# A change to a kernel

A Trainium2 kernel in raw Bass. Each change is traced through the code before it is run; then its result is given, and at the end why.

## The inputs

The reference program's inputs, by name, type and shape:

~~~text
x: float32 [6250, 512]
src: int32 [100000]
dst: int32 [100000]
L0_gnn_W1: float32 [512, 256]
L0_gnn_b1: float32 [256]
L0_gnn_W2: float32 [256, 512]
L0_gnn_b2: float32 [512]
L0_mix_kqv_w: float32 [512, 1536]
L0_mix_kqv_b: float32 [1536]
L0_mix_proj_w: float32 [512, 512]
L0_mix_proj_b: float32 [512]
L0_mix_n1_g: float32 [512]
L0_mix_n1_b: float32 [512]
L0_mix_n2_g: float32 [512]
L0_mix_n2_b: float32 [512]
L0_mix_mlp_w1: float32 [512, 512]
L0_mix_mlp_b1: float32 [512]
L0_mix_mlp_w2: float32 [512, 512]
L0_mix_mlp_b2: float32 [512]
L0_mix_w: float32 [256, 512]
L0_ffn_fc1_w: float32 [256, 512]
L0_ffn_fc1_b: float32 [256]
L0_ffn_fc2_w: float32 [256, 256]
L0_ffn_fc2_b: float32 [256]
~~~

## The kernel

This version passes the check below. Parts that the changes do not touch are left out, as marked.

~~~python
from contextlib import ExitStack
import numpy as np
import concourse.bass as bass
from concourse import mybir
F32, F32R, F16, BF16, I32 = (mybir.dt.float32, mybir.dt.float32r, mybir.dt.float16, mybir.dt.bfloat16,
                              mybir.dt.int32)
ALU, ACT = mybir.AluOpType, mybir.ActivationFunctionType
N, D, E = 6250, 512, 100000
P, NT = 125, 50
STEPS = NT // 2
HID, M, HL = 256, 256, 256
KC, KH = D // 128, HID // 128
RW = HID + 1
EDGE_ROWS, EDGE_COLS = P, E // P
COLS = 1024
PAIRS = E // 256 + NT
BP = 4
BATCHES = PAIRS // BP
RING = 3 * BP
# ... lines 20 to 45 left out
def pair_counts():
# ... lines 47 to 54 left out
    done = lambda v: start + sum(third[:v])
    assert done(len(third)) == PAIRS
    assert all(done(lag + u - 1) >= PAIRS - NT + 2 * u + 2 for u in range(STEPS))
    return turn, second, between, third, lag
def spread(count, parts):
    return [count * (i + 1) // parts - count * i // parts for i in range(parts)]
TURN, SECOND, BETWEEN, THIRD, LAG = pair_counts()
LAST = STEPS + LAG
# ... lines 63 to 71 stand in the diff
        self.j, self.s = u // 2, u % 2
        self.g = u + STEPS * max(0, phase - 1)
        self.n = self.g
        self.b, self.loads = self.n % 2, self.n // 2
def each_step(phase):
    return [Step(phase, u) for u in range(STEPS)]
def build_program(nc, d):
    ctx = ExitStack()
    with ctx:
# ... lines 81 to 85 left out
        def sem(name):
            counters.append(new_sem(name))
            return counters[-1]
# ... lines 89 to 92 left out
        ACC = sb("acc", NT * RW)
        STEP_WORDS, CONST_WORDS = 12736, 6600
        EDGE_WORDS, LATE_WORDS, ATT_WORDS = 2560, 2 * KC * (D + HID + M), 2 * KC * (2 * D + M)
        with ExitStack() as shared:
            WEIGHTS, STEP, CONST = (shared.enter_context(nc.sbuf_tensor("sb_" + name, [128, words], F32)) for name, words in (
# ... lines 98 to 102 left out
        XH, XL = sb("x_high", XT_WORDS), sb("x_low", XT_WORDS)
# ... lines 104 to 125 left out
        acc = ACC[:, :].rearrange("p (t f) -> p t f", f=RW)
# ... lines 127 to 151 left out
        gnn2_w, fc1e, fc2_w, hT3 = late(KH, D), late(2, HL), late(2, HL), late(2, KC, 2 * P)
# ... lines 153 to 161 left out
        ident = const(128)
        pmat = const(KH, D)
        b1_bc, bv_bc, bvp_bc, mb2_bc, b2_bc, fb2_bc = (
# ... lines 165 to 171 left out
        kqb, m1b, f1b, mean_w = const(2 * KC), const(KC), const(2), const(128)
# ... lines 173 to 177 left out
        stat6 = const(2, 6)
# ... lines 179 to 182 left out
        mvs, tiny, quiet, pool_tiny = const(2, 2), const(1), const(2), const(2)
        s1_ = carver(STEP)
        s1_(2, KC, 2 * P)
        xt = s1_(2, KC, 2 * P)
        xh, xl = (v[:, :].rearrange("p (s c r) -> p s c r", s=2, c=KC) for v in (XH, XL))
# ... lines 188 to 202 left out
        s3_ = carver(STEP)
        x3, y3, h3, gT3 = s3_(2, 2, D), s3_(2, 2, D), s3_(2, D), s3_(KC, 2 * P)
        z3 = x3
        z4 = [s3_(2, D) for _ in range(3)] + [v[:, s] for v in (x3, y3) for s in (0, 1)]
        z_of = lambda t: z4[SLOT[t.u]]
        accT, t4, xn4 = s3_(KH, 2 * P), s3_(D), s3_(D)
        ll, llT, gT4, dlt, quarter = s3_(HL), s3_(2, P), s3_(2, P), s3_(HL), s3_(HL)
        ve, rs, up, nm4, mv4 = s3_(2, 2), s3_(2, 2), s3_(2, 2), s3_(2, 2), s3_(2, 2, 2)
        nms = s3_(2)
        interp, fc1_t = (z4[h].rearrange("p a (b c) -> p (a b) c", c=HL) for h in (0, 1))
        bank = [ctx.enter_context(nc.psum_tensor(f"bank{i}", [128, 512], F32)) for i in range(6)]
# ... lines 214 to 219 stand in the diff
        table = nc.dram_tensor("hidden_rows", [N, HID], F32).ap()
        y_d = nc.dram_tensor("y_rows", [N, D], F32).ap()
        z_d = nc.dram_tensor("z_rows", [N, D], F32).ap()
# ... lines 223 to 225 left out
        all_engines = sem("phase_end")
        pair = lambda name: [sem(name + "0"), sem(name + "1")]
        e_in, c_in, proj_in, late_in, rows_in = (sem(n) for n in (
            "edges_in", "sort_consts_in", "proj_in", "late_in", "late_rows_in"))
        gnn_in, r_in, w_in, w2_in, v_in, iota_in = (new_sem(n) for n in (
            "r_weights_in", "norm_weights_in", "k_weights_in", "q_weights_in", "v_weights_in", "slot_numbers_in"))
# ... lines 232 to 238 stand in the diff
        split, k_mm, w_mm, w_ok, sq, ex, nx, v_mm, kpn_ok = (sem(n) for n in (
            "x_split", "kq_products", "kqw_products", "kqw_rows", "kq_squared", "exps",
            "square_sums", "v_products", "kp_scaled"))
        (h_rows, tr, h_t, feat, feat_c, r_up, r_ok, kadd, hk_mm, qn, qt, qtc,
         y_mm, y_read, zadd, z_ok, m_mm, hits, g_mm, g_add, x_high) = (sem(n) for n in (
# ... lines 244 to 246 left out
        r_high, r_low = sem("r_high_halves"), sem("r_low_halves")
        a_tr, a_t, a_mm = sem("acc_transposed"), sem("accT"), sem("w2_products")
        y_ok = pair("y_rows")
        with_b2, x1_ok, var_ok, rs_ok, llr, ll_tr, ll_t, f1, gl, f2, dl, xu, o_ok = (sem(n) for n in (
# ... lines 251 to 255 left out
        ev_fc = sem("fc_in")
        dve_self, pool_self = sem("dve_self"), sem("pool_self")
        dve_own = [sem(f"dve_own{i}") for i in range(4)]
# ... lines 259 to 268 left out
        def _(sp):
            def load_rows(t):
                sp.dma_start(x_in[0:P, t.b], x_d[:, t.u * 2:t.u * 2 + 2, :]).then_inc(x_ld[t.b], 16)
            def load_xt(t):
                sp.dma_start(xt[:, t.b].rearrange("p a b -> p (a b)"),
                             d["x_t"][:, t.u * (KC * 2 * P):(t.u + 1) * (KC * 2 * P)]).then_inc(xt_ld[t.b], 16)
# ... lines 275 to 284 left out
            for t, s in ((ident, "ident"), (iota_p, "iota_p"), (after_tile, "after_tile"), (part4, "part4")):
# ... lines 286 to 295 left out
            for t in each_step(1):
                sp.wait_ge(w_mm, t.g * 2 + 3)
# ... lines 298 to 305 left out
            for t in each_step(2):
                if t.u + 2 < STEPS:
                    sp.wait_ge(v_mm, t.u + 2)
                    load_xt(passes[t.n + 2])
                store_y(t)
            sp.wait_ge(v_mm, STEPS + 1)
# ... lines 312 to 321 left out
            def load_z(u):
                k = SLOT[u]
                if USE[u] > 0:
                    sp.wait_ge(o_st[k], 16 * USE[u] + 1)
                elif k < 3:
                    sp.wait_ge(ev("pe_fc1"), 1)
                else:
                    sp.wait_ge(zadd, STEPS + 1)
                    sp.wait_ge(h_rows, STEPS + 1)
                    z_stored(steps[STEPS - 2])
                    z_stored(steps[STEPS - 1])
                z_stored(steps[u])
                sp.dma_start(z4[k][0:P], rows(z_d)[:, u * 2:u * 2 + 2, :]).then_inc(z_ld[k], 16)
            def store_z(t):
                sp.wait_ge(z_ok, t.u + 2)
# ... lines 337 to 339 left out
            def late_io(v):
                a, b = v, v - LAG
                if 0 < a <= STEPS:
                    store_z(steps[a - 1])
                if 0 <= b + 2 < MORE_SLOTS:
                    load_z(b + 2)
                if MORE_SLOTS <= b + 4 < STEPS:
                    load_z(b + 4)
                if 0 < a and a + 1 < STEPS:
                    z_stored(steps[a - 1])
                    load_xd(steps[a + 1].j, steps[a + 1].s)
                if a + 2 < STEPS:
                    sp.wait_ge(zadd, a + 2)
# ... lines 353 to 362 stand in the diff
                load_xd(0, s)
                load_yd(0, s)
            for t, s in ((mb2_bc, "L0_mix_mlp_b2"), (b2_bc, "L0_gnn_b2")):
# ... lines 366 to 370 left out
            for k in range(7):
                sp.wait_ge(o_st[k], 16 * SLOT.count(k) + 1)
        @block.gpsimd
        def _(pool):
            blank = float(np.array((KEY_BASE + BLANK_TILE) << (SRC_BITS + 7) | 127 << DST_BITS, np.int32).view(np.float32))
            def loads(done, pairs):
# ... lines 377 to 382 left out
            for odd, value in ((0, blank), (1, -blank)):
                pool.memset(keys[0].rearrange("p (h c) -> p h c", c=2)[:, :, odd], value).then_inc(ev("blanks"), 1)
# ... lines 385 to 391 left out
            def pool_seq(inst):
                pool_n[0] += 1
                inst.then_inc(pool_self, 1)
# ... lines 395 to 406 left out
            def low_halves(t):
                pool.wait_ge(r_high, t.u + 2)
                high, low = parted_h[t.b][0:P, :, 0:HID], parted_h[t.b][0:P, :, HID:2 * HID]
                pool.tensor_tensor(low, acc[0:P, t.u * 2:t.u * 2 + 2, 0:HID], high, ALU.subtract).then_inc(r_low, 1)
# ... lines 411 to 422 left out
            def gathers(end):
                for n in range(issued[0], min(end, PAIRS)):
                    if n == 0:
                        pool.wait_ge(w_mm, STEPS * 2 + 1)
                    if n >= RING:
                        pool.wait_ge(g_mm, n - RING + 2)
                    for h in (0, 1):
                        pool.indirect_dma_start(
                            out=ring[:, n % RING * 2 + h, 0:HID], out_offset=None, in_=table,
                            in_offset=bass.IndirectOffsetOnAxis(ap=row_of[:, n, h:h + 1], axis=0)
                            ).then_inc(gathered[n % RING], 16)
                issued[0] = max(issued[0], min(end, PAIRS))
# ... lines 435 to 462 stand in the diff
            pe.wait_ge(ev("consts"), 1)
            def mean(bk, raw, n):
# ... lines 465 to 472 left out
            mean(BA, gnn1_raw, HID).then_inc(made("gnn1_mean")[0], 1)
# ... lines 474 to 517 left out
            bias_row(BC, v_raw).then_inc(made("v_raw")[0], 1)
            means("q", q_raw, folded_q, vb_q, wt, (BG, BH[:, 0:M], BH[:, M:2 * M]))
            pe.wait_ge(*made("v_gained"))
            mean(BC, v_raw, D).then_inc(made("v_mean")[0], 1)
# ... lines 522 to 527 left out
            def k_products(t, m):
                if m == 0:
                    pe.wait_ge(split, t.n + 2)
                pe.wait_ge(sq, t.g * 2 + 1)
                product((BA, BE)[m][0:P, :], t, m, w1_parts, WK, D).then_inc(k_mm, 1)
                pe.wait_ge(w_ok, t.g * 2 + 1)
                pe.wait_ge(r_up, t.u * 2 + 1)
                product((BB, BF)[m][0:P, :], t, m, w1_parts, WR, HID + M).then_inc(w_mm, 1)
# ... lines 536 to 543 left out
            def sort_part(u):
# ... lines 545 to 549 left out
                elif u == SORTED + 2:
                    pe.wait_ge(ev("past"), 1)
                    pe.matmul(BH[:, 0:PAIRS], ones_h[0:NT, :], past[0:NT, :], start=True, stop=True).then_inc(ev("pe_tiles"), 1)
# ... lines 553 to 560 left out
            def phase1(t, last):
# ... lines 562 to 569 left out
                pe.wait_ge(x_ld[t.b], t.loads * 16 + 17)
# ... lines 571 to 598 left out
            def groups(count):
                for n in range(group_at[0], group_at[0] + count):
                    if n % BP == 0:
                        pe.wait_ge(hits, n // BP + 2)
                    pe.wait_ge(gathered[n % RING], 32 * (n // RING + 1))
                    if n >= 2:
                        pe.wait_ge(g_add, n)
                    for h in (0, 1):
                        bk, one_hot, row = (BE, BH)[n % 2], hit[n // BP % 2][:, n % BP * 2 + h, :], ring_h[:, n % RING * 2 + h]
                        if h == 0:
                            pe.matmul(bk[0:P, 0:RW], one_hot, row[:, LOW_AND_ONE], start=True, stop=False)
                        mm = pe.matmul(bk[0:P, 0:HID], one_hot, row[:, HIGH], start=False, stop=False)
                        if h == 1:
                            mm = pe.matmul(bk[0:P, 0:RW], one_hot, row[:, LOW_AND_ONE], start=False, stop=True)
                    mm.then_inc(g_mm, 1)
                group_at[0] += count
            def phase2(t, last):
                banks, counts = (BC, BD), spread(SECOND[t.u], 8)
                for m in (0, 1):
# ... lines 618 to 625 left out
                    if m == 1:
                        mm.then_inc(v_mm, 1)
# ... lines 628 to 680 left out
            pe.wait_ge(g_add, group_at[0] + 1)
# ... lines 682 to 689 left out
            def transposes(t):
                pe.wait_ge(h_rows, t.g + 2)
                pe.wait_ge(h_t, t.g * 2 + 1)
                for bk, cs in ((BF, (0, 1)), (BG, (2, 3))):
                    for i, c in enumerate(cs):
                        for m in (0, 1):
                            last = pe.transpose(bk[:, i * 250 + m * P:i * 250 + m * P + P],
                                                h3[0:P, m, c * 128:(c + 1) * 128], ident[0:P, 0:P])
                    last.then_inc(tr, 1)
            def features(t, i):
                bk = (BA, BB)[i]
                pe.wait_ge(h_t, t.g * 2 + 3)
                pe.wait_ge(feat_c, t.g * 2 + i + 1)
                if i == 1:
                    pe.wait_ge(dl, max(1, t.u - LAG + 1))
                for c in (2 * i, 2 * i + 1):
                    for k in range(KC):
                        last = pe.matmul(bk[:, (c % 2) * 250:(c % 2) * 250 + 2 * P],
                                         mlp1_w[:, k, c * 128:(c + 1) * 128], hT3[:, t.s, k, :],
                                         start=k == 0, stop=k == KC - 1)
                last.then_inc(feat, 1)
            def mlp2(t, i):
                pe.wait_ge(feat_c, t.u * 2 + i + 2)
                for m in (0, 1):
                    for k in (2 * i, 2 * i + 1):
                        mm = pe.matmul((BC, BD)[m][0:P, :], gT3[:, k, m * P:(m + 1) * P], mlp2_w[:, k, :],
                                       start=k == 0, stop=k == KC - 1)
                if i == 1:
                    mm.then_inc(m_mm, 1)
            def tail_weights():
                pe.wait_ge(ev_fc, 33)
                for i in range(2):
                    for k in range(i, i + 3):
                        mm = pe.matmul(BC[:, i * HL:(i + 1) * HL], interp[:, k, i * 128:(i + 1) * 128], fc1_t[:, k, :],
                                       start=k == i, stop=k == i + 2)
# ... lines 725 to 736 stand in the diff
                pe.wait_ge(a_t, t.u + 2)
                for m in (0, 1):
# ... lines 739 to 744 stand in the diff
                pe.wait_ge(z_ok, min(STEPS, t.u + LAG) + 1)
                for c in (0, 1):
                    mm = pe.transpose(BC[:, c * P:(c + 1) * P], ll[0:P, c * 128:(c + 1) * 128], ident[0:P, 0:P])
                mm.then_inc(ll_tr, 1)
            def fc1(t):
                pe.wait_ge(ll_t, t.u + 2)
# ... lines 751 to 762 stand in the diff
            steps = each_step(0)
            transposes(steps[0])
# ... lines 765 to 804 stand in the diff
            act.wait_ge(ev("consts"), 1)
            def stats(t):
                act.wait_ge(x_ld[t.b], t.loads * 16 + 17)
# ... lines 808 to 812 left out
                act.activation(nmean[0:P, bass.ds(t.u * 2, 2)], sum_x[0:P, bass.ds(t.u * 2, 2)], ACT.Copy,
                               scale=-1.0 / D).then_inc(st_mean, 1)
# ... lines 815 to 819 left out
            def copy_hT(t, dst):
                for i, bk in ((0, BF), (1, BG)):
                    act.wait_ge(tr, t.g * 2 + i + 2)
                    act.copy(dst[:, t.s, 2 * i:2 * i + 2, :].rearrange("p a b -> p (a b)"), bk[:, 0:500]).then_inc(h_t, 1)
            def exps(t, banks, used):
# ... lines 825 to 829 left out
                act.activation(nxd[0:P, :], hsq[0:P, :], ACT.Copy, scale=-0.5).then_inc(nx, 1)
                act.wait_ge(nx, t.g + 2)
                used(t)
                for m in (0, 1):
                    act.wait_ge(w_ok, t.g * 2 + m + 2)
                    act.activation(kp[0:P, m], kw[0:P, m], ACT.Exp, bias=nxd[0:P, m:m + 1]).then_inc(ex, 1)
            def next_step(t):
                return Step(t.phase, t.u + 1)
            def high_parts(t, used, value):
                act.wait_ge(xt_ld[t.b], t.loads * 16 + 17)
                act.wait_ge(used, value + 1)
                act.copy(xh[:, t.b].bitcast(F32R), xt[:, t.b]).then_inc(x_high, 1)
# ... lines 842 to 844 left out
            for t in each_step(1):
# ... lines 846 to 848 left out
                exps(t, (BA, BE), lambda t: act.wait_ge(kadd, t.u + 1))
# ... lines 850 to 855 left out
                act.activation(acc[0:P, t.u * 2:t.u * 2 + 2, 0:HID], rt[0:P], ACT.Relu).then_inc(r_ok, 1)
                act.wait_ge(r_st[t.b], 16 * (t.u // 2) + 1)
                act.activation(parted_h[t.b][0:P, :, 0:HID], rt[0:P], ACT.Relu).then_inc(r_high, 1)
                if 0 < t.u < STEPS - 1:
                    stats(next_step(t))
                if t.u == SORTED + 5:
                    act.wait_ge(ev("rows_listed"), 1)
                    for raw, off, n in ((v_raw, WV, D), (q_raw, WQ, D), (folded_q, WQW, M)):
                        mm = act.copy(w2_parts[:, 0, :, off:off + n].bitcast(F32R), raw)
                    mm.then_inc(ev("qv_high"), 1)
            def phase2(t, last):
                exps(t, (BA, BG), lambda t: act.wait_ge(qn, t.u + 1))
# ... lines 868 to 873 stand in the diff
            act.activation(tmp_a[0:P, :], mv[0:P, :, 1], ACT.Sqrt, bias=eps_c[0:P, 1:2]).then_inc(ev("a_s3"), 1)
            act.wait_ge(ev("v_s3"), 1)
            def norm_rows(t):
                act.wait_ge(y_ld[t.s], t.j * 16 + 17)
                act.wait_ge(tr, t.g * 2 + 1)
                for m in (0, 1):
                    last = act.activation(h3[0:P, m], y3[0:P, t.s, m], ACT.Identity,
                                          scale=s12[0:P, t.u * 2 + m:t.u * 2 + m + 1], bias=nm12[0:P, t.u * 2 + m:t.u * 2 + m + 1])
                last.then_inc(h_rows, 1)
            def gelus(t, i):
                act.wait_ge(feat, t.g * 2 + i + 2)
                for c in (2 * i, 2 * i + 1):
                    mm = act.activation(gT3[:, c, :], (BA, BB)[i][:, (c % 2) * 250:(c % 2) * 250 + 250], ACT.Gelu,
                                        bias=m1b[:, c:c + 1])
                mm.then_inc(feat_c, 1)
# ... lines 889 to 895 stand in the diff
                act.copy(llT.rearrange("p a b -> p (a b)"), BC[:, 0:2 * P]).then_inc(ll_t, 1)
            def tail_gelus(t):
# ... lines 898 to 917 stand in the diff
            norm_rows(steps[0])
            copy_hT(steps[0], hT3)
            for v in range(LAST):
                a, b = v, v - LAG
# ... lines 922 to 927 left out
                    gelus(steps[a], 0)
                if 0 <= b < STEPS:
# ... lines 930 to 947 stand in the diff
            n_self = [0]
            def seq(inst):
                n_self[0] += 1
                inst.then_inc(dve_self, 1)
                dve.wait_ge(dve_self, n_self[0] + 1)
# ... lines 953 to 974 left out
            def sort_op(inst):
                sort_n[0] += 1
                inst.then_inc(sort_ok, 1)
# ... lines 978 to 1031 left out
            def low_parts(t):
                dve.wait_ge(x_high, t.n + 2)
                dve.tensor_tensor(xl[:, t.b].bitcast(F32R), xt[:, t.b], xh[:, t.b], ALU.subtract).then_inc(split, 1)
# ... lines 1035 to 1106 left out
            class Chain:
                def __init__(self, s, per):
                    self.sem, self.per = s, per
                def start(self, t):
                    self.t, self.n = t, 0
                def __call__(self, inst):
                    self.n += 1
                    inst.then_inc(self.sem, 1)
                def wait(self):
# ... lines 1116 to 1138 stand in the diff
                    last_keys = sorted_keys.bitcast(I32).rearrange("p (q c) -> p q c", c=256)[:, :, 255]
                    ts(last_bits, last_keys, SRC_BITS + 7, ALU.logical_shift_right)
                    ts(last_tile, last_bits, float(KEY_BASE), ALU.subtract)
                    dve.tensor_tensor(within, last_tile.unsqueeze(2).to_broadcast([128, 4, NT]),
                                      iota_p[:, 0:NT].unsqueeze(1).to_broadcast([128, 4, NT]), ALU.is_le
# ... lines 1144 to 1149 left out
                elif u == SORTED + 1:
# ... lines 1151 to 1153 left out
                    dve.tensor_scalar(past[0:NT, :], iota_g[0:NT, :], end_g[0:NT, 0:1], None, ALU.is_ge).then_inc(ev("past"), 1)
# ... lines 1155 to 1177 left out
            for t in each_step(1):
# ... lines 1179 to 1185 left out
                for m in (0, 1):
                    kqw_rows(t, m, (BB, BF)[m][0:P, HID:HID + M], bkw_bc, m + 1)
                    dve.wait_ge(r_high, t.u + 1)
                    dve.scalar_tensor_tensor(out=rt[0:P, m], in0=(BB, BF)[m][0:P, 0:HID], scalar=s1[0:P, t.u * 2 + m:t.u * 2 + m + 1],
                                             in1=b1_bc[0:P, :], op0=ALU.mult, op1=ALU.add).then_inc(r_up, 1)
# ... lines 1191 to 1193 left out
                dve.tensor_tensor(kps[0:P], kps[0:P], kp[0:P], ALU.add).then_inc(kadd, 1)
# ... lines 1195 to 1203 left out
            def add_groups(count):
                for n in range(added[0], added[0] + count):
                    if n % BP == 0:
                        _, here = nc.values_load_multi_w_load_instructions(
                            pair_off[0:1, n:n + BP], engines=[mybir.EngineType.DVE], min_val=0, max_val=(NT - 1) * RW,
                            skip_runtime_bounds_check_because="the offsets are clamped where they are written")
                        offs.update(zip(range(n, n + BP), here))
                    dve.wait_ge(g_mm, n + 2)
                    if n > 0:
                        dve.wait_ge(g_add, n + 1)
                    dst = ACC[0:P, bass.ds(offs[n], RW)]
                    dve.tensor_tensor(dst, dst, (BE, BH)[n % 2][0:P, 0:RW], ALU.add).then_inc(g_add, 1)
                    if n % BP == BP - 1 and n // BP + 2 < BATCHES:
                        one_hots(n // BP + 2)
                added[0] += count
            dve.wait_ge(w_mm, STEPS * 2 + 1)
# ... lines 1220 to 1228 left out
            add_groups(TURN // 2)
            dve.wait_ge(ev("qv_high"), 1)
            for raw, off, n in ((v_raw, WV, D), (q_raw, WQ, D), (folded_q, WQW, M)):
                mm = dve.tensor_tensor(w2_parts[:, 1, :, off:off + n].bitcast(F32R), raw, w2_parts[:, 0, :, off:off + n],
                                       ALU.subtract)
# ... lines 1234 to 1240 stand in the diff
                own.wait()
                own(dve.tensor_scalar(tiny[0:1, 0:1], stat6[0:1, 0, 0:1], 1.0, None, ALU.mult))
                for m in (0, 1):
# ... lines 1244 to 1250 stand in the diff
            dve.wait_ge(ev("pe_kptv"), 1)
            for i, bk in ((0, BC), (1, BD)):
                dve.tensor_copy(kptv[:, 2 * i:2 * i + 2, :].rearrange("p a b -> p (a b)"), bk[:, :])
            dve.drain().then_inc(ev("kptv"), 1)
            q_rows(Step(2, 0))
# ... lines 1256 to 1260 left out
            def phase2(t, more, last):
                counts = spread(SECOND[t.u], 8)
# ... lines 1263 to 1267 left out
                own2.wait()
                own2(dve.tensor_scalar(den[0:P, :], den[0:P, :], 256.0 * EPS_ATTN, None, ALU.add))
                own2.wait()
                own2(dve.reciprocal(rden[0:P, :], den[0:P, :]))
                own2.wait()
                own2(dve.tensor_tensor(rden[0:P, :], rden[0:P, :], sinv12[0:P, bass.ds(t.u * 2, 2)], ALU.mult))
                own2.wait()
                dve.wait_ge(qt, t.u + 1)
                for m in (0, 1):
                    mm = dve.tensor_scalar(kpn[0:P, m], kp[0:P, m], rden[0:P, m:m + 1], None, ALU.mult)
                mm.then_inc(qn, 1)
# ... lines 1279 to 1287 stand in the diff
                dve.wait_ge(y_st[t.s], t.j * 16 + 1)
                for m, bk in enumerate((BC, BD)):
                    dve.wait_ge(y_mm, t.u * 2 + m + 2)
                    dve.scalar_tensor_tensor(out=y_out[0:P, t.s, m], in0=bk[0:P, :], scalar=s12[0:P, bass.ds(t.u * 2 + m, 1)],
                                             in1=bvp_bc[0:P, :], op0=ALU.mult, op1=ALU.add).then_inc(y_read, 1)
                    add_groups(counts[6 + m])
                dve.wait_ge(y_read, t.u * 2 + 3)
                row_stats(y_out[0:P, t.s], t, own2).then_inc(y_ok[t.s], 1)
# ... lines 1296 to 1312 left out
            own3, own4 = Chain(dve_own[2], 1), Chain(dve_own[3], 8)
            dve.wait_ge(rows_in, 7 * 16 + 1)
            seq(dve.tensor_scalar(fb2_bc[:, :], fb2_bc[:, :], 0.5, None, ALU.mult))
            def skip_rows(t):
# ... lines 1317 to 1319 left out
                dve.tensor_tensor(z3[0:P, t.s], x3[0:P, t.s], y3[0:P, t.s], ALU.add).then_inc(zadd, 1)
# ... lines 1321 to 1323 left out
            def z_rows(t):
                own3.wait()
                dve.wait_ge(m_mm, t.u + 2)
                for m, bk in ((0, BC), (1, BD)):
                    mm = dve.tensor_tensor(z3[0:P, t.s, m], z3[0:P, t.s, m], bk[0:P, :], ALU.add)
                mm.then_inc(z_ok, 1)
            def add_b2(t):
                dve.wait_ge(z_ld[SLOT[t.u]], 16 * USE[t.u] + 17)
                dve.wait_ge(g_add, PAIRS - NT + 2 * t.u + 2 + 1)
                z = z_of(t)
                for m in (0, 1):
                    mm = dve.scalar_tensor_tensor(out=z[0:P, m], in0=b2_bc[0:P, :], scalar=acc[0:P, t.u * 2 + m, HID:RW],
                                                  in1=z[0:P, m], op0=ALU.mult, op1=ALU.add)
                mm.then_inc(with_b2, 1)
# ... lines 1338 to 1354 stand in the diff
                    mm = dve.bn_aggr(mv4[0:P, t.s, m, :], stat6[0:P, m, :])
                own4(mm)
                own4.wait()
                dve.tensor_scalar(ve[0:P, t.s], mv4[0:P, t.s, :, 1], EPS1, None, ALU.add).then_inc(var_ok, 1)
            def ll_rows(t):
                z = z_of(t)
# ... lines 1361 to 1371 stand in the diff
                dve.wait_ge(ll_tr, t.u + 1)
                dve.scalar_tensor_tensor(out=ll[0:P], in0=cols[:, :, 0], scalar=nms[0:P, t.s:t.s + 1], in1=cols[:, :, 1],
                                         op0=ALU.add, op1=ALU.add).then_inc(llr, 1)
                dve.wait_ge(llr, t.u + 2)
                own4(dve.scalar_tensor_tensor(out=quarter[0:P], in0=ll[0:P], scalar=-0.25, in1=fb2_bc[0:P, :],
                                              op0=ALU.mult, op1=ALU.add))
# ... lines 1378 to 1389 stand in the diff
                    o = z_of(t)[0:P, m].rearrange("p (c m) -> p c m", m=2)
                    mm = dve.tensor_tensor(o, o, dlt[0:P].unsqueeze(2).to_broadcast([P, HL, 2]), ALU.add)
                mm.then_inc(o_ok, 1)
            steps = each_step(0)
# ... lines 1394 to 1414 stand in the diff
    "L0_mix_proj_b": (D,), "L0_mix_n1_g": (D,), "L0_mix_n1_b": (D,), "L0_mix_n2_g": (D,), "L0_mix_n2_b": (D,),
    "L0_mix_mlp_w1": (D, D), "L0_mix_mlp_b1": (D,), "L0_mix_mlp_w2": (D, D), "L0_mix_mlp_b2": (D,),
    "L0_ffn_fc1_b": (HL,), "L0_ffn_fc2_b": (HL,),
# ... lines 1418 to 1453 left out
~~~

## The check

Each version is built for the chip and then run in the instruction-level simulator with its race detector on. The run must end, and the outputs must be finite and agree with the reference within bounds. A version can fail by a data race, a semaphore race, a deadlock, NaN or inf, wrong values, a read of memory that it has not written, or a refusal by the build. The simulator fills memory that was never written with NaN and refuses most reads of bytes that still belong to an earlier tile. The race detector takes semaphore waits and drains, with what follows from them, as order. Queue order serves between TensorE's matmuls and transposes, except in the row-tile case below; on another engine it does not order a compute instruction's write after an earlier compute instruction's read, whatever the distance. It also counts as data races, when nothing orders them, two engines on one PSUM bank and 32-partition quadrant, reads included; two matmuls from different row tiles of one tiling mode into one bank and quadrant; and two Pool instructions in which different Q7 cores both read or both write the same 16 partitions, the cores being counted from each operand's start partition. A wait on an engine's compute instruction covers its earlier compute instructions. Most reads of SBUF or PSUM bytes last written under another tensor's name are refused, padding included.

## Change 1, to the kernel above

~~~diff
--- before.py
+++ after.py
@@ -63,9 +63,8 @@
 MORE_SLOTS = STEPS + 5 - LAG
 SLOT = [u % 3 if u < MORE_SLOTS else (3 + u - MORE_SLOTS) % 7 for u in range(STEPS)]
 USE = [SLOT[:u].count(SLOT[u]) for u in range(STEPS)]
-GATHERED = next(v for v in range(LAST) if TURN + sum(SECOND) + BETWEEN + sum(THIRD[:v]) + RING >= PAIRS)
-BY_POOL = GATHERED + 2 - LAG
-assert MORE_SLOTS >= 4 and BY_POOL > MORE_SLOTS
+IN_BANKS = STEPS - LAG + 1
+assert MORE_SLOTS >= 4 and IN_BANKS >= 1
 class Step:
     def __init__(self, phase, u):
         self.phase, self.u = phase, u
@@ -214,6 +213,14 @@
         BA, BB, BC, BD, BE, BF = bank
         turn_bank = ctx.enter_context(nc.psum_tensor("turn_bank", [128, COLS], F32))
         BG, BH = turn_bank[:, 0:512], turn_bank[:, 512:1024]
+        def x1_of(t, m):
+            if t.u < IN_BANKS:
+                return z_of(t)[0:P, m]
+            return ((BF, BG), (BA, BD))[t.u % 2][m][0:P, :]
+        def sums_bank(t):
+            return BF if t.u <= IN_BANKS else BB
+        def fc1_out(t):
+            return BD if t.u + LAG < STEPS else BC[:, 2 * P:4 * P]
         def rows(t):
             return t.rearrange("(p t) f -> p t f", t=NT)
         x_d, out_d = rows(d["x"]), rows(d["out"])
@@ -232,7 +239,7 @@
         x_ld, xt_ld, x3_ld, y_ld = (pair(n) for n in ("x_in", "xT_in", "x3_in", "y_in"))
         r_st, y_st, z_st = (pair(n) for n in ("r_stored", "y_stored", "z_stored"))
         z_ld, o_st = ([sem(f"{n}{k}") for k in range(7)] for n in ("z_in", "out_stored"))
-        pool_b2, pool_o, b2_rows = sem("z_with_b2_by_pool"), sem("out_rows_by_pool"), sem("b2_rows")
+        up_ok = sem("x1_up")
         gathered = [new_sem(f"gathered{k}") for k in range(RING)]
         st_sum, st_mean, st_sq, scaled = (sem(n) for n in ("stat_sums", "stat_means", "stat_squares", "row_scales"))
         sort_ok, sort_tr = sem("sort_exchanges"), sem("keys_transposed")
@@ -353,10 +360,7 @@
                     sp.wait_ge(h_rows, a + 2)
                     load_yd(steps[a + 2].j, steps[a + 2].s)
                 if 0 <= b < STEPS:
-                    if b < BY_POOL:
-                        sp.wait_ge(o_ok, b + 2)
-                    else:
-                        sp.wait_ge(pool_o, b - BY_POOL + 2)
+                    sp.wait_ge(o_ok, b + 2)
                     sp.dma_start(out_d[:, b * 2:b * 2 + 2, :], z4[SLOT[b]][0:P]).then_inc(o_st[SLOT[b]], 16)
             steps = each_step(0)
             for s in (0, 1):
@@ -435,28 +439,12 @@
             def roots(t):
                 pool.wait_ge(var_ok, t.u + 2)
                 pool.tensor_tensor(rs[0:P, t.s], ve[0:P, t.s], neg_half[0:P, :], ALU.pow).then_inc(rs_ok, 1)
-            def out_rows(t):
-                pool.wait_ge(dl, t.u + 2)
-                pool.wait_ge(xu, t.u + 2)
-                for m in (0, 1):
-                    o = z_of(t)[0:P, m].rearrange("p (c m) -> p c m", m=2)
-                    mm = pool.tensor_tensor(o, o, dlt[0:P].unsqueeze(2).to_broadcast([P, HL, 2]), ALU.add)
-                mm.then_inc(pool_o, 1)
-            def add_b2(t):
-                pool.wait_ge(z_ld[SLOT[t.u]], 16 * USE[t.u] + 17)
-                pool.wait_ge(b2_rows, t.u - BY_POOL + 2)
-                z = z_of(t)[0:P]
-                pool.tensor_tensor(z, z, h3[0:P], ALU.add).then_inc(pool_b2, 1)
             steps = each_step(0)
             for v in range(LAST):
                 gathers(TURN + sum(SECOND) + BETWEEN + sum(THIRD[:v]) + RING)
                 b = v - LAG
                 if 0 <= b + 1 < STEPS:
                     roots(steps[b + 1])
-                if BY_POOL <= b < STEPS:
-                    out_rows(steps[b])
-                if BY_POOL <= b + 2 < STEPS:
-                    add_b2(steps[b + 2])
         @block.tensor
         def _(pe):
             pe.wait_ge(ev("counters_set"), 1)
@@ -725,12 +713,15 @@
                 mm.then_inc(ev("pe_fc1"), 1)
                 pe.wait_ge(ev("a_fc1"), 1)
             def acc_transposes(t):
-                pe.wait_ge(h_t, min(2 * STEPS, (t.u + LAG) * 2) + 1)
-                pe.wait_ge(x1_ok, t.u + 1)
+                if t.u <= IN_BANKS:
+                    pe.wait_ge(h_t, min(2 * STEPS, (t.u + LAG) * 2) + 1)
+                    pe.wait_ge(x1_ok, t.u + 1)
+                else:
+                    pe.wait_ge(dl, t.u - 1)
                 pe.wait_ge(g_add, PAIRS - NT + 2 * t.u + 2 + 1)
                 for c in range(KH):
                     for m in (0, 1):
-                        mm = pe.transpose(BF[:, c * 250 + m * P:c * 250 + (m + 1) * P],
+                        mm = pe.transpose(sums_bank(t)[:, c * 250 + m * P:c * 250 + (m + 1) * P],
                                           acc[0:P, t.u * 2 + m, c * 128:(c + 1) * 128], ident[0:P, 0:P])
                 mm.then_inc(a_tr, 1)
             def w2_products(t):
@@ -739,6 +730,23 @@
                     for c in range(KH):
                         mm = pe.matmul((BF, BG)[m][0:P, :], accT[:, c, m * P:(m + 1) * P], gnn2_w[:, c, :],
                                        start=c == 0, stop=c == KH - 1)
+                mm.then_inc(a_mm, 1)
+            def x1_opened(t, m):
+                pe.wait_ge(with_b2, t.u + 2)
+                pe.wait_ge(xu, t.u)
+                pe.wait_ge(llr, t.u)
+                if t.u < IN_BANKS + 2:
+                    pe.wait_ge(h_t, 2 * STEPS + 1)
+                    pe.wait_ge(x1_ok, IN_BANKS + 1)
+                    pe.wait_ge(feat_c, 2 * STEPS + 1)
+                    pe.wait_ge(z_ok, STEPS + 1)
+                pe.matmul(x1_of(t, m), ident[0:P, 0:P], z_of(t)[0:P, m], start=True, stop=False)
+            def x1_products(t):
+                pe.wait_ge(a_t, t.u + 2)
+                for m in (0, 1):
+                    for c in range(KH):
+                        mm = pe.matmul(x1_of(t, m), accT[:, c, m * P:(m + 1) * P], gnn2_w[:, c, :],
+                                       start=False, stop=c == KH - 1)
                 mm.then_inc(a_mm, 1)
             def ll_transposes(t):
                 pe.wait_ge(llr, t.u + 2)
@@ -751,12 +759,14 @@
                 pe.wait_ge(gl, t.u + 1)
                 for h in (0, 1):
                     for i in (0, 1):
-                        mm = pe.matmul(BD[:, h * P:(h + 1) * P], fc1e[:, i, h * 128:(h + 1) * 128], llT[:, i, :],
+                        mm = pe.matmul(fc1_out(t)[:, h * P:(h + 1) * P], fc1e[:, i, h * 128:(h + 1) * 128], llT[:, i, :],
                                        start=i == 0, stop=i == 1)
                 mm.then_inc(f1, 1)
             def fc2(t):
                 pe.wait_ge(gl, t.u + 2)
                 pe.wait_ge(dl, t.u + 1)
+                if t.u + LAG >= STEPS:
+                    pe.wait_ge(a_t, min(STEPS, t.u + 3) + 1)
                 for c in (0, 1):
                     mm = pe.matmul(BB[0:P, 0:HL], gT4[:, c, :], fc2_w[:, c, :], start=c == 0, stop=c == 1)
                 mm.then_inc(f2, 1)
@@ -765,40 +775,55 @@
             for v in range(LAST):
                 a, b = v, v - LAG
                 counts = spread(THIRD[v], 4)
-                if 0 <= b + 1 < STEPS and a < STEPS:
-                    acc_transposes(steps[b + 1])
                 if a < STEPS:
+                    if 0 <= b + 1:
+                        acc_transposes(steps[b + 1])
                     features(steps[a], 0)
                     groups(counts[0])
-                if 0 <= b + 1 < STEPS:
-                    w2_products(steps[b + 1])
-                if a >= STEPS:
-                    groups(counts[0] + counts[1])
-                if 0 <= b < STEPS:
-                    ll_transposes(steps[b])
-                if a < STEPS:
+                    if 0 <= b + 1:
+                        w2_products(steps[b + 1])
+                    if 0 <= b:
+                        ll_transposes(steps[b])
                     features(steps[a], 1)
-                if 0 <= b < STEPS:
-                    fc1(steps[b])
-                if a < STEPS:
+                    if 0 <= b:
+                        fc1(steps[b])
                     groups(counts[1])
                     pe.wait_ge(z_ok, a + 1)
                     if a == 2:
                         tail_weights()
-                    if b >= 0:
+                    if 0 <= b:
                         pe.wait_ge(gl, b + 2)
                     mlp2(steps[a], 0)
-                groups(counts[2])
-                if 0 <= b < STEPS:
+                    groups(counts[2])
+                    if 0 <= b:
+                        fc2(steps[b])
+                    mlp2(steps[a], 1)
+                    if a + 1 < STEPS:
+                        pe.wait_ge(x1_ok, max(0, b + 2) + 1)
+                        transposes(steps[a + 1])
+                    groups(counts[3])
+                    if a + 1 == STEPS:
+                        acc_transposes(steps[b + 2])
+                else:
+                    more = b + 2 < STEPS
+                    if a == STEPS:
+                        for m in (0, 1):
+                            x1_opened(steps[b + 1], m)
+                        x1_products(steps[b + 1])
+                    ll_transposes(steps[b])
+                    if more:
+                        acc_transposes(steps[b + 2])
+                        x1_opened(steps[b + 2], 0)
+                    groups(counts[0])
+                    fc1(steps[b])
+                    if more:
+                        x1_opened(steps[b + 2], 1)
+                    groups(counts[1])
                     fc2(steps[b])
-                if a < STEPS:
-                    mlp2(steps[a], 1)
-                if a + 1 < STEPS:
-                    pe.wait_ge(x1_ok, max(0, b + 2) + 1)
-                    transposes(steps[a + 1])
-                groups(counts[3])
-                if a + 1 >= STEPS and b + 2 < STEPS:
-                    acc_transposes(steps[b + 2])
+                    groups(counts[2])
+                    if more:
+                        x1_products(steps[b + 2])
+                    groups(counts[3])
         @block.scalar
         def _(act):
             act.wait_ge(ev("counters_set"), 1)
@@ -868,6 +893,10 @@
                 act.wait_ge(qt, t.u + 2)
                 act.wait_ge(y_mm, t.u * 2 + 1)
                 act.copy(qpT.rearrange("p a b -> p (a b)"), BF[:, 0:500]).then_inc(qtc, 1)
+                if t.u + 2 < STEPS:
+                    high_parts(Step(2, t.u + 2), v_mm, t.u + 1)
+            for u in (0, 1):
+                high_parts(Step(2, u), w_mm, STEPS * 2)
             for t in each_step(2):
                 phase2(t, t.u == STEPS - 1)
             phase_end(act, 1)
@@ -889,7 +918,7 @@
             def copy_accT(t):
                 act.wait_ge(a_tr, t.u + 2)
                 act.wait_ge(a_mm, t.u + 1)
-                act.copy(accT.rearrange("p a b -> p (a b)"), BF[:, 0:500]).then_inc(a_t, 1)
+                act.copy(accT.rearrange("p a b -> p (a b)"), sums_bank(t)[:, 0:500]).then_inc(a_t, 1)
             def copy_llT(t):
                 act.wait_ge(ll_tr, t.u + 2)
                 act.wait_ge(f1, t.u + 1)
@@ -898,20 +927,15 @@
                 act.wait_ge(f1, t.u + 2)
                 act.wait_ge(f2, t.u + 1)
                 for h in (0, 1):
-                    mm = act.activation(gT4[:, h, :], BD[:, h * P:(h + 1) * P], ACT.Gelu, bias=f1b[:, h:h + 1])
+                    mm = act.activation(gT4[:, h, :], fc1_out(t)[:, h * P:(h + 1) * P], ACT.Gelu, bias=f1b[:, h:h + 1])
                 mm.then_inc(gl, 1)
-            def counted_b2(t):
-                act.wait_ge(g_add, PAIRS - NT + 2 * t.u + 2 + 1)
-                act.wait_ge(tr, STEPS * 2 + 1)
-                act.wait_ge(pool_b2, t.u - BY_POOL + 1)
-                for m in (0, 1):
-                    mm = act.activation(h3[0:P, m], b2_bc[0:P, :], ACT.Copy, scale=acc[0:P, t.u * 2 + m, HID:RW])
-                mm.then_inc(b2_rows, 1)
             def scaled_rows(t):
-                act.wait_ge(llr, t.u + 2)
+                act.wait_ge(up_ok, t.u + 2)
+                if t.u < IN_BANKS:
+                    act.wait_ge(llr, t.u + 2)
                 z = z_of(t)
                 for m in (0, 1):
-                    mm = act.activation(z[0:P, m], z[0:P, m], ACT.Identity, scale=up[0:P, t.s, m:m + 1],
+                    mm = act.activation(z[0:P, m], x1_of(t, m), ACT.Identity, scale=up[0:P, t.s, m:m + 1],
                                         bias=nm4[0:P, t.s, m:m + 1])
                 mm.then_inc(xu, 1)
             steps = each_step(0)
@@ -930,18 +954,21 @@
                     copy_llT(steps[b])
                 if a < STEPS:
                     gelus(steps[a], 1)
+                elif b + 2 < STEPS:
+                    copy_accT(steps[b + 2])
                 if 0 <= b < STEPS:
                     tail_gelus(steps[b])
+                if 0 <= b < IN_BANKS:
                     scaled_rows(steps[b])
                 if a == 2:
                     act.wait_ge(ev("pe_fc1"), 1)
                     act.activation(fc1e.rearrange("p a b -> p (a b)"), BC[:, :], ACT.Copy, scale=0.5).then_inc(ev("a_fc1"), 1)
                 if a + 1 < STEPS:
                     copy_hT(steps[a + 1], hT3)
-                elif b + 2 < STEPS:
+                elif a + 1 == STEPS:
                     copy_accT(steps[b + 2])
-                    if b + 2 >= BY_POOL:
-                        counted_b2(steps[b + 2])
+                if a >= STEPS and b + 1 < STEPS:
+                    scaled_rows(steps[b + 1])
         @block.vector
         def _(dve):
             dve.wait_ge(ev("counters_set"), 1)
@@ -1116,23 +1143,12 @@
                     dve.wait_ge(self.sem, self.t.u * self.per + self.n + 1)
             def next_step(t):
                 return Step(t.phase, t.u + 1)
-            def split_x(t, used, value, own):
-                dve.wait_ge(xt_ld[t.b], t.loads * 16 + 17)
-                dve.wait_ge(used, value + 1)
-                own(dve.tensor_copy(xh[:, t.b].bitcast(F32R), xt[:, t.b]))
-                own.wait()
-                dve.tensor_tensor(xl[:, t.b].bitcast(F32R), xt[:, t.b], xh[:, t.b], ALU.subtract).then_inc(split, 1)
             def kqw_rows(t, m, bk, row, ready):
                 dve.wait_ge(w_mm, t.g * 2 + ready + 1)
                 dve.wait_ge(ex, t.g * 2 + 1)
                 dve.scalar_tensor_tensor(out=kw[0:P, m], in0=bk, scalar=s12[0:P, t.u * 2 + m:t.u * 2 + m + 1],
                                          in1=row[0:P, :], op0=ALU.mult, op1=ALU.add).then_inc(w_ok, 1)
             own1 = Chain(dve_own[0], 1)
-            class Once:
-                def __call__(self, inst):
-                    seq(inst)
-                def wait(self):
-                    pass
             def rank_part(u):
                 if u == SORTED:
                     dve.wait_ge(sort_ok, sort_n[0] + 1)
@@ -1234,7 +1250,7 @@
             seq(mm)
             dve.drain().then_inc(ev("qv_split"), 1)
             for u in (0, 1):
-                split_x(Step(2, u), w_mm, STEPS * 2, Once())
+                low_parts(Step(2, u))
             def row_stats(rows_sb, t, own):
                 for m in (0, 1):
                     own(dve.bn_stats(stat6[0:P, m, :], rows_sb[:, m, :]))
@@ -1244,7 +1260,7 @@
                     own(dve.bn_aggr(mvs[0:P, m, :], stat6[0:P, m, :]))
                 own.wait()
                 return dve.tensor_copy(mv[0:P, bass.ds(t.u * 2, 2), :], mvs[0:P])
-            own2 = Chain(dve_own[1], 11)
+            own2 = Chain(dve_own[1], 10)
             def q_rows(t):
                 for m in (0, 1):
                     kqw_rows(t, m, BB[0:P, m * M:(m + 1) * M], bqw_bc, 2)
@@ -1279,9 +1295,7 @@
                 add_groups(counts[0] + counts[1])
                 add_groups(counts[2] + counts[3] + counts[4])
                 if more:
-                    split_x(Step(2, t.u + 2), v_mm, t.u + 1, own2)
-                else:
-                    own2(dve.memset(quiet[0:1, last:last + 1], 0.0))
+                    low_parts(Step(2, t.u + 2))
                 if not last:
                     q_rows(next_step(t))
                 add_groups(counts[5])
@@ -1338,17 +1352,15 @@
             def x1_rows(t):
                 own4.start(t)
                 z = z_of(t)
-                if t.u < BY_POOL:
+                dve.wait_ge(a_mm, t.u + 2)
+                if t.u < IN_BANKS:
                     dve.wait_ge(with_b2, t.u + 2)
-                else:
-                    dve.wait_ge(pool_b2, t.u - BY_POOL + 2)
-                dve.wait_ge(a_mm, t.u + 2)
-                for m in (0, 1):
-                    mm = dve.tensor_tensor(z[0:P, m], z[0:P, m], (BF, BG)[m][0:P, :], ALU.add)
-                mm.then_inc(x1_ok, 1)
-                dve.wait_ge(x1_ok, t.u + 2)
-                for m in (0, 1):
-                    own4(dve.bn_stats(stat6[0:P, m, :], z[0:P, m]))
+                    for m in (0, 1):
+                        mm = dve.tensor_tensor(z[0:P, m], z[0:P, m], (BF, BG)[m][0:P, :], ALU.add)
+                    mm.then_inc(x1_ok, 1)
+                    dve.wait_ge(x1_ok, t.u + 2)
+                for m in (0, 1):
+                    own4(dve.bn_stats(stat6[0:P, m, :], x1_of(t, m)))
                 own4.wait()
                 own4(dve.tensor_scalar(tiny[0:1, 0:1], stat6[0:1, 0, 0:1], 1.0, None, ALU.mult))
                 for m in (0, 1):
@@ -1361,11 +1373,11 @@
                 dve.wait_ge(rs_ok, t.u + 2)
                 own4(dve.scalar_tensor_tensor(out=nm4[0:P, t.s], in0=mv4[0:P, t.s, :, 0], scalar=-1.0, in1=rs[0:P, t.s],
                                               op0=ALU.mult, op1=ALU.mult))
-                dve.tensor_scalar(up[0:P, t.s], rs[0:P, t.s], 1.0, None, ALU.add)
-                own4(dve.tensor_scalar(xn4[0:P], z[0:P, 1], rs[0:P, t.s, 1:2], None, ALU.mult))
+                dve.tensor_scalar(up[0:P, t.s], rs[0:P, t.s], 1.0, None, ALU.add).then_inc(up_ok, 1)
+                own4(dve.tensor_scalar(xn4[0:P], x1_of(t, 1), rs[0:P, t.s, 1:2], None, ALU.mult))
                 own4.wait()
                 dve.tensor_scalar(nms[0:P, t.s:t.s + 1], nm4[0:P, t.s, 0:1], nm4[0:P, t.s, 1:2], 2.0, ALU.add, ALU.mult)
-                own4(dve.scalar_tensor_tensor(out=t4[0:P], in0=z[0:P, 0], scalar=rs[0:P, t.s, 0:1],
+                own4(dve.scalar_tensor_tensor(out=t4[0:P], in0=x1_of(t, 0), scalar=rs[0:P, t.s, 0:1],
                                               in1=xn4[0:P], op0=ALU.mult, op1=ALU.add))
                 own4.wait()
                 cols = t4[0:P].rearrange("p (c m) -> p c m", m=2)
@@ -1378,12 +1390,8 @@
                 own4.wait()
             def out_rows(t):
                 dve.wait_ge(f2, t.u + 2)
-                if t.u > BY_POOL:
-                    dve.wait_ge(pool_o, t.u - BY_POOL + 1)
                 dve.scalar_tensor_tensor(out=dlt[0:P], in0=BB[0:P, 0:HL], scalar=0.5, in1=quarter[0:P],
                                          op0=ALU.mult, op1=ALU.add).then_inc(dl, 1)
-                if t.u >= BY_POOL:
-                    return
                 dve.wait_ge(dl, t.u + 2)
                 dve.wait_ge(xu, t.u + 2)
                 for m in (0, 1):
@@ -1394,21 +1402,33 @@
             for v in range(LAST):
                 a, b = v, v - LAG
                 counts = spread(THIRD[v], 4)
-                if 0 <= b + 1 < min(STEPS, BY_POOL):
-                    add_b2(steps[b + 1])
                 if a < STEPS:
+                    if 0 <= b + 1:
+                        add_b2(steps[b + 1])
                     skip_rows(steps[a])
-                if 0 <= b + 1 < STEPS:
-                    x1_rows(steps[b + 1])
-                add_groups(counts[0] + counts[1])
-                if 0 <= b < STEPS:
+                    if 0 <= b + 1:
+                        x1_rows(steps[b + 1])
+                    add_groups(counts[0] + counts[1])
+                    if 0 <= b:
+                        out_rows(steps[b])
+                    if 0 <= b + 1:
+                        ll_rows(steps[b + 1])
+                    add_groups(counts[2])
+                    z_rows(steps[a])
+                    add_groups(counts[3])
+                else:
+                    if a == STEPS:
+                        add_b2(steps[b + 1])
+                        add_b2(steps[b + 2])
+                    if b + 1 < STEPS:
+                        x1_rows(steps[b + 1])
+                    if b + 3 < STEPS:
+                        add_b2(steps[b + 3])
+                    add_groups(counts[0] + counts[1])
+                    if b + 1 < STEPS:
+                        ll_rows(steps[b + 1])
                     out_rows(steps[b])
-                if 0 <= b + 1 < STEPS:
-                    ll_rows(steps[b + 1])
-                add_groups(counts[2])
-                if a < STEPS:
-                    z_rows(steps[a])
-                add_groups(counts[3])
+                    add_groups(counts[2] + counts[3])
 IN_SHAPES = {
     "x": (N, D), "src": (E,), "dst": (E,), "L0_gnn_W1": (D, HID), "L0_gnn_b1": (HID,), "L0_gnn_W2": (HID, D),
     "L0_gnn_b2": (D,), "L0_mix_kqv_w": (D, 3 * D), "L0_mix_kqv_b": (3 * D,), "L0_mix_proj_w": (D, D),
~~~

### Trace

1. The hunks in order.
- Constants: `BY_POOL` becomes `IN_BANKS = STEPS - LAG + 1`.
- New `x1_of`, `sums_bank` and `fc1_out` touch BF/BG, BA/BD, BB and BC.
- Semaphores `pool_b2, pool_o, b2_rows` go and `up_ok` arrives.
- SP waits only on `o_ok` for output stores.
- Pool loses `out_rows` and `add_b2`.
- PE: `acc_transposes` gets other waits, `x1_opened` and `x1_products` are new, `fc1` and `fc2` change bank and waits, and the loop is split at `a < STEPS`.
- ACT: `high_parts` joins phase 2, `counted_b2` goes, and `scaled_rows` reads `x1_of`.
- DVE: `split_x` becomes `low_parts`, `own2` has 10 per step instead of 11, `x1_rows` and `ll_rows` read `x1_of`, and the tail order is new.

2. Are the names removed from Pool still used? SP, PE, ACT and DVE no longer name `pool_o`, `pool_b2` or `b2_rows`. DVE `out_rows` now does every step and increments `o_ok`, and SP waits `o_ok >= b + 2`. For b=24 that is 26, the starting 1 plus 25 increments, by the counting the other waits use. This closes.

3. Does the phase 2 split keep its order? ACT runs `high_parts(Step(2, u), w_mm, STEPS * 2)` for u=0,1, so it waits w_mm>=51, after every phase 1 product. DVE `low_parts` waits `x_high >= t.n + 2`; for Step(2,0) n=25, so 27: the start, 25 phase 1 halves (their calls are left out) and one more. For u=2, in step 0, ACT waits `v_mm >= 2`, step 0's product, which is the last read of that half of `xh`. The DVE write to `xl` follows through `x_high`. The order holds.
Could it block? ACT reaches the call after `qt >= t.u + 2` and `qtc`. Those rest on `qn`, which DVE increments before `low_parts`. No cycle is visible.

4. Chain counts. `own2` loses one increment in both branches: the `split_x` copy or the `quiet` memset. 11 becomes 10. `own4` has two bn_stats, tiny, aggr, nm4, xn4, t4 and quarter, which is 8, the constant in `Chain(dve_own[3], 8)`. The `up` instruction had no increment before and now has `up_ok` alone. Both counts agree.

5. New operands. `pe.matmul(x1_of(t, m), ident[0:P, 0:P], z_of(t)[0:P, m], start=True, stop=False)` has 125 contraction rows, 125 output rows and 512 fp32 columns, one bank. `x1_products` adds with `start=False` in the same bank. The identity product seeds through PE, as the Trainium skill's PSUM page asks for a nonzero seed. VectorE and ScalarE may read PSUM, and each DVE read here has one PSUM tensor input. All are legal.

6. Banks in the tail. The first bank step is u=IN_BANKS, opened at v=25, since b+1 = 25-LAG+1. It waits `h_t >= 51`, `feat_c >= 51`, `z_ok >= 26` and `x1_ok >= IN_BANKS + 1`, so the earlier readers of BG, BA and BD are done, and `x1_products` waits `a_t` for `copy_accT`'s read of BF.
The next step uses the other parity. Step IN_BANKS+2 returns to the first pair and waits `xu >= t.u` and `llr >= t.u`, which are steps up to t.u-2 of both consumers. Old ACT and DVE reads are therefore covered before PE rewrites. BC holds the `ll` transposes in columns 0..249 and fc1 in 250..499. ACT's gelu of step b ends before `fc2(b)` through `gl >= b + 2`, so the next `ll_transposes` on PE comes after it. This closes too.

7. BB in the tail: the sums of step b+2 go there, while DVE reads BB for `dlt`. `acc_transposes` waits `dl >= t.u - 1`, with t.u=b+2, so dl>=b+1, which covers step b-1's `dlt`. `fc2(b)` waits `a_t >= min(25, b + 3) + 1`, so step b+2's copy out of BB has finished. This closes.

8. Do ACT and DVE meet on the x1 banks of one step? In the old form x1 was in SBUF and `scaled_rows` waited `llr >= t.u + 2`. The new wait is
`act.wait_ge(up_ok, t.u + 2)` followed by `if t.u < IN_BANKS: act.wait_ge(llr, t.u + 2)`.
For t.u=IN_BANKS only `up_ok` remains. DVE's `ll_rows` runs in this order:
`dve.tensor_scalar(up...).then_inc(up_ok, 1)`;
`xn4` from `x1_of(t, 1)`;
`nms`;
`t4` from `x1_of(t, 0)`;
`llr`.
The two bank reads stand after the increment. A wait on `up_ok` covers earlier DVE instructions, not these.

9. With numbers: v=25, t.u=IN_BANKS. If it is even, x1 is in BF and BG. ACT's `scaled_rows(steps[b + 1])` reads BF, then BG, at partitions 0..124. DVE reads BG for `xn4` and BF for `t4`, in the same partitions. All four quadrants coincide. For the next, odd step the pair is BA and BD, and it recurs through u=24.

10. Could another wait order them? Before this call at v=25 ACT runs `copy_llT(b)`, `copy_accT(b+2)` and `tail_gelus(b)`; their waits on `ll_tr`, `a_tr`, `a_mm`, `f1` and `f2` concern the llr of step b at most. The `llr` of step b+1 is consumed by PE at v=26 in `ll_transposes`. Nor does DVE wait on `xu` of this step between `up` and `t4`: its `own4.wait()` calls are on its own counter and `xu >= t.u + 2` comes later, in `out_rows`. Lines 922 to 927 are left out, but they are unchanged, and a wait there on step b+1 is not shown. The pair is unordered. The Trainium skill's PSUM page lists a ScalarE read with a VectorE read on one bank and quadrant as a collision, and the check counts reads too.

11. Could the run stop first? At v=25 DVE issues `add_b2(steps[b + 2])` before `add_groups(counts[0] + counts[1])`, and PE issues `acc_transposes(steps[b + 2])` before `groups(counts[0])`. Both need `done(25) >= 390 + 2(27-LAG) + 2`, while the printed assertion promises that only for done(26). `add_b2(steps[b + 3])` leads by one more. Whether `THIRD` has that slack lies in the left-out lines of `pair_counts`, so a deadlock stays possible and unproved.

12. Weighing: the ACT and DVE reads of step 8 share banks on every schedule with no ordering, from the first bank-held step onward. The possible stop of step 11 depends on unseen counts. The forecast is a data race reported on a PSUM bank, BF/BG or BA/BD, between `scaled_rows` and `ll_rows`.

Verdict before the run: it fails with a data race (chance of passing: 7 in 100).

### Result

The version deadlocked.

~~~text
DeadlockException: Deadlock detected!
simulate(): machine quiescent with 5 timeline(s) still parked — deadlock:
  Core 0: PE waits for ACT, ACT waits for PE.
  Core 0: PE is stuck at I-12155 (EventSemaphore, just before kernel.py:743): s_x1_scaled (Sem207) is 3 and must be >= 4. ACT I-14772 (Activation, kernel.py:938) would add 1, but comes 5 instructions after I-14766, where ACT is stuck; 22 more instructions would add to it.
  Core 0: ACT is stuck at I-14766 (EventSemaphore, just before kernel.py:930): s_fc1 (Sem203) is 3 and must be >= 4. PE I-12170 (Matmult, kernel.py:762) would add 1, but comes 13 instructions after I-12155, where PE is stuck; 22 more instructions would add to it.
  Core 0: PL is stuck at I-3988 (RegisterMove, just before kernel.py:434): s_group_products (Sem186) is 414 and must be >= 415. PE I-12164 (Matmult, kernel.py:600) would add 1, but comes 8 instructions after I-12155, where PE is stuck; 26 more instructions would add to it.
  Core 0: SP is stuck at I-612 (DMACopy, kernel.py:364): s_out_rows (Sem208) is 3 and must be >= 4. DVE I-21552 (TensorTensor, kernel.py:1399) would add 1, but comes 21 instructions after I-21517, where DVE is stuck; 22 more instructions would add to it.
  Core 0: DVE is stuck at I-21517 (EventSemaphore, just before kernel.py:1349): s_z_in2 (Sem128) is 17 and must be >= 33. SP I-615 (DMACopy, kernel.py:341) would add 16, but comes 2 instructions after I-612, where SP is stuck; 2 more instructions would add to it.
~~~

## Trying a fix

The message holds two cycles, with LAG=23 and IN_BANKS=3. At v=25 PE's x1_opened(4) waits xu>=4, step 2's scaled_rows; ACT reaches that only after tail_gelus(2), whose f1>=4 needs fc1(2), later on PE. DVE's new add_b2(b+3), step 5, waits z_in2>=33; SP must first store step 2, whose out_rows stands later on DVE. Drop xu/llr waits for each bank pair's first use, since the other waits cover it. Put add_b2(b+2) before out_rows(b). The printed assertion promises step b+2's sums only after iteration v's groups, so both engines should finish them first. Two further slips: ll_rows(b+1) overwrites quarter before out_rows(b) reads it, and scaled_rows needs llr against the bank collision of trace step 8.

~~~diff
--- before.py
+++ after.py
@@ -734,6 +734,4 @@
             def x1_opened(t, m):
                 pe.wait_ge(with_b2, t.u + 2)
-                pe.wait_ge(xu, t.u)
-                pe.wait_ge(llr, t.u)
                 if t.u < IN_BANKS + 2:
                     pe.wait_ge(h_t, 2 * STEPS + 1)
@@ -741,4 +739,7 @@
                     pe.wait_ge(feat_c, 2 * STEPS + 1)
                     pe.wait_ge(z_ok, STEPS + 1)
+                else:
+                    pe.wait_ge(xu, t.u)
+                    pe.wait_ge(llr, t.u)
                 pe.matmul(x1_of(t, m), ident[0:P, 0:P], z_of(t)[0:P, m], start=True, stop=False)
             def x1_products(t):
@@ -812,17 +813,14 @@
                         x1_products(steps[b + 1])
                     ll_transposes(steps[b])
+                    groups(sum(counts))
                     if more:
                         acc_transposes(steps[b + 2])
                         x1_opened(steps[b + 2], 0)
-                    groups(counts[0])
                     fc1(steps[b])
                     if more:
                         x1_opened(steps[b + 2], 1)
-                    groups(counts[1])
                     fc2(steps[b])
-                    groups(counts[2])
                     if more:
                         x1_products(steps[b + 2])
-                    groups(counts[3])
         @block.scalar
         def _(act):
@@ -932,6 +930,5 @@
             def scaled_rows(t):
                 act.wait_ge(up_ok, t.u + 2)
-                if t.u < IN_BANKS:
-                    act.wait_ge(llr, t.u + 2)
+                act.wait_ge(llr, t.u + 2)
                 z = z_of(t)
                 for m in (0, 1):
@@ -1420,14 +1417,12 @@
                     if a == STEPS:
                         add_b2(steps[b + 1])
-                        add_b2(steps[b + 2])
                     if b + 1 < STEPS:
                         x1_rows(steps[b + 1])
-                    if b + 3 < STEPS:
-                        add_b2(steps[b + 3])
-                    add_groups(counts[0] + counts[1])
+                    add_groups(sum(counts))
+                    if b + 2 < STEPS:
+                        add_b2(steps[b + 2])
+                    out_rows(steps[b])
                     if b + 1 < STEPS:
                         ll_rows(steps[b + 1])
-                    out_rows(steps[b])
-                    add_groups(counts[2] + counts[3])
 IN_SHAPES = {
     "x": (N, D), "src": (E,), "dst": (E,), "L0_gnn_W1": (D, HID), "L0_gnn_b1": (HID,), "L0_gnn_W2": (HID, D),
~~~

Each tail wait now rests on an earlier iteration or on work placed before it: step b+2's row load follows only the store of b-1, and the asserted group counts suffice. Bank readers finish before reuse, and quarter survives until it is read. The main risks are a wait in the left-out ACT lines or in one_hots, and a race that the deadlock hid in the first bank-held steps. The printed order closes, so a pass is more likely than not. Chance of passing: 80 in 100.

The patched version passed the check.

The pass confirms that both cycles are gone; the patched version was not run on a chip. The patch cures them but over-orders: running all groups first gives up their overlap with `fc1` and `fc2`, and no run shows a need for it. The `quarter` and `llr` hunks were not tested alone. "Follows only the store of b-1" is false from step 7 on, which `load_z(b + 4)` loads earlier. The `up_ok` wait is now redundant.

## Why change 1 failed

An in-order queue stops at a wait whose increment depends on its own later instruction. The rule comes from code and message, and it decides both cycles. Before the change PE had no `xu` wait, and DVE awaited step 5's rows in `add_b2(steps[b + 1])` at b = 4, two trips after its `out_rows` of step 2, so the slot was freed before its next rows were awaited. The old assertion `BY_POOL > MORE_SLOTS`, with `MORE_SLOTS` at 7, leaves Pool only steps from 8 on. A chip would hang too; the Trainium skill's hang guide lists unsatisfiable semaphore waits as a cause.

The trace in hindsight. Step 6 went wrong. It read the `xu` wait as cover for old readers and never asked whether PE could reach the instructions that feed it. At a == STEPS, b equals `IN_BANKS - 1`, so `scaled_rows(steps[b])` still comes in this trip, behind `tail_gelus` and `fc1(steps[b])`. That follows for any LAG.

Step 11 looked for a deadlock in the group counts. At the stop these were not short: the wait for step 4 is `g_add >= 401`, while `g_mm` at 414 means 413 products done. The patched version puts the groups first. No step compared `add_b2(steps[b + 3])` with the slot that step 5 shares with step 2, though `SLOT` and `load_z` are printed. Nor did a step set the new tail order against `quarter`, a single buffer that `ll_rows(steps[b + 1])` writes before `out_rows(steps[b])` reads it.

The race of steps 8 to 10 is likely real by the code, but the run stopped before `scaled_rows(steps[3])`, so it was not reached. In the patched version `scaled_rows` always waits `llr`. Step 9 left the parity open; kernel step 3 uses BA/BD first. Step 10's list of what ACT runs at v = 25 before `scaled_rows(steps[b + 1])` is incomplete: `scaled_rows(steps[b])` also runs there. Its `llr` wait concerns step b only, so the race argument stands, but it is the very call that PE's `xu` wait needs. Step 12 was wrong to place the race on every schedule, since this run stops before it.

To carry over. When a software-pipelined loop is reordered at its phase change, take each new or moved wait, beginning with the first tail trip, and check that its increment does not depend, directly or through other engines, on something the waiting engine issues later.
